# A change to a kernel

A Trainium2 kernel in raw Bass. Each change is traced through the code before it is run; then its result is given, and at the end why.

## The inputs

From the reference program:

~~~python
kernel_name = 'mk_vit_tower_d1_tok_img768_r4_f0a727'
~~~

The reference program's inputs, by name, type and shape:

~~~text
x: float32 [64, 3, 224, 224]
L0_tok_W_lin: float32 [192, 768]
L0_tok_b_lin: float32 [192]
L0_tok_cls_token: float32 [1, 192]
L0_attn_qkv_weight: float32 [576, 192]
L0_attn_proj_weight: float32 [192, 192]
L0_ffn_gate_weight: float32 [8, 192]
L0_ffn_gate_bias: float32 [8]
L0_ffn_w1: float32 [8, 128, 192]
L0_ffn_w2: float32 [8, 192, 128]
L0_ffn_w3: float32 [8, 128, 192]
L0_ffn_sw1: float32 [128, 192]
L0_ffn_sw2: float32 [192, 128]
L0_ffn_sw3: float32 [128, 192]
~~~

## The kernel

This version passes the check below. Parts that the changes do not touch are left out, as marked.

~~~python
from contextlib import ExitStack
import concourse.bass as bass
from concourse import mybir
F32 = mybir.dt.float32
F16 = mybir.dt.float16
ACT = mybir.ActivationFunctionType
ALU = mybir.AluOpType
AX = mybir.AxisListType
IMAGES = 64
CHANNELS, SIDE, GRID = 3, 224, 14
PS = SIDE // GRID
PATCHES = GRID * GRID
TOKENS = PATCHES + 1
PCHUNKS = CHANNELS * PS * PS // 128
TR = 99
SLOTS = 2 * TR
KEYS = (TR - 1, TR)
C = 192
KC = C // 2
HEADS, D = 12, 16
PAIRS = HEADS // 2
QUAD = 4
QUADS = HEADS // QUAD
HS = 64
CHUNKS = HEADS // 2
KSHIFT = D
VB = 32
EXPERTS, INTER = 8, 128
NE = EXPERTS + 1
EGROUPS = 4
TOTAL = IMAGES * TOKENS
LANES = 4
GT = 128 * LANES
FULL = TOTAL // GT
REST = (TOTAL - FULL * GT) // LANES
SX = 64.0
SW = 256.0
SS = SX * SW
SV = 16.0
SQ = 16.0
SA = 64.0
EPS = 1e-5
UNROLL = 8
HB = 8
def reached(value):
    return not isinstance(value, int) or value > 0
def settle(eng, settled):
    eng.sem_inc(settled, 1)
class Index:
    def __init__(self, i, c, unroll=UNROLL, limit=IMAGES):
        self.i, self.c, self.unroll, self.limit = i, c, unroll, limit
    def back(self, d):
        return Index(self.i, self.c - d, self.unroll, self.limit)
    @property
    def known(self):
        return isinstance(self.i, int)
    def active(self):
        return not self.known or 0 <= self.unroll * self.i + self.c < self.limit
    def times(self, per, plus=0):
        return self.i * (self.unroll * per) + (self.c * per + plus)
    def halves(self, per, plus=0):
        return self.i * (self.unroll // 2 * per) + (self.c // 2 * per + plus)
    def quarters(self, per, plus=0):
        return self.i * (self.unroll // 4 * per) + (self.c // 4 * per + plus)
    def mod(self, m):
        return self.c % m
def vit_layer(nc, xp, w_lin, bias_cls, w_qkv, w_proj, w_gate, gate_bias, w13, w2,
              ident, before4, before8, out):
    hidden_dram = nc.dram_tensor("hidden_dram", [IMAGES, TOKENS, C], F32).ap()
    with ExitStack() as ctx:
        def sb(name, shape, dt=F32):
            return ctx.enter_context(nc.sbuf_tensor(name, shape, dt))
        def sem(name):
            return ctx.enter_context(nc.semaphore(name))
        with ExitStack() as passing:
            def sa(name, shape, dt=F32):
                return passing.enter_context(nc.sbuf_tensor(name, shape, dt))
            def stage(name, shape):
                return sa(name, shape)
            def split_pair(name, shape):
                return sb(name + "_hi", shape, F16), sb(name + "_lo", shape, F16)
# ... lines 82 to 135 left out
def phase_a(nc, xp, hidden_dram, sem, bufs):
# ... lines 137 to 148 left out
    with ExitStack() as ctx:
        def ps(name, shape, dt=F32):
            return ctx.enter_context(nc.psum_tensor(name, shape, dt))
# ... lines 152 to 160 left out
        KFIRST = HEADS * HS + KSHIFT
# ... lines 162 to 179 left out
        PIECES = NE + NE // 3 + 1
        FIRST_PIECE = 6
# ... lines 182 to 196 left out
        hln_done, hrstd_done, qkln_done, qkrstd_done = (
            sem("hln_done"), sem("hrstd_done"), sem("qkln_done"), sem("qkrstd_done"))
        def run(step):
            for k in range(IMAGES + 5):
                step(Index(0, k))
        block = ctx.enter_context(nc.Block())
        @block.sync
        def _(sp):
            def load(n):
                q = n.mod(3)
                if reached(n.times(2, -4)):
                    sp.wait_ge(xlo_done, n.times(2, -4))
                sp.dma_start(xin[q][:], xp[n.times(1)]).then_inc(x_in[q], 16)
            def store(n):
                p = n.mod(2)
                sp.wait_ge(h2_done, n.times(1, 1))
                image = hidden_dram[n.times(1)]
                sp.dma_start(image[1:TOKENS].rearrange("(t p) c -> p t c", t=2),
                             h2[p][0:TR - 1, :, :]).then_inc(h2_out[p], 16)
                sp.dma_start(image[0:1], h2[p][TR - 1:TR, 1, :]).then_inc(h2_out[p], 16)
            def load_weight(n):
                tile, dram = weights[n]
                sp.dma_start(tile[:], dram).then_inc(w_loaded[n], 16)
            def step(k):
                if k.c == 2:
                    for n in (W_13, W_2, W_GATE):
                        load_weight(n)
                    for tile, dram in consts_b:
                        sp.dma_start(tile[:], dram).then_inc(consts_b_loaded, 16)
                if k.back(5).active():
                    store(k.back(5))
                if k.back(-3).active():
                    load(k.back(-3))
            load_weight(W_LIN)
            load(Index(0, 0))
            load_weight(W_QKV)
            for tile, dram in consts_a:
                sp.dma_start(tile[:], dram).then_inc(consts_a_loaded, 16)
            load(Index(0, 1))
            load_weight(W_PROJ)
            load(Index(0, 2))
            run(step)
            sp.wait_ge(consts_b_loaded, 16 * len(consts_b))
            for p in range(2):
                sp.wait_ge(h2_out[p], 32 * (IMAGES // 2))
        @block.tensor
        def _(pe):
# ... lines 244 to 274 left out
            def from_xT(outs, t, cols):
                s = slice(t * TR, (t + 1) * TR)
                return products(outs, xT_hi[:, :, s], xT_lo[:, :, s], qkv_hi[:, :, cols], qkv_lo[:, :, cols])
# ... lines 278 to 351 left out
            def step(k):
                n1, n2, n3, n4, n5 = (k.back(d) for d in (1, 2, 3, 4, 5))
                if n4.active():
                    attend(n4, 1)
                if n2.active():
                    if n2.c == 0:
                        pe.wait_ge(consts_a_loaded, 16 * len(consts_a))
                    pe.wait_ge(xnorm_done, n2.times(2, 2))
                    if reached(n2.times(2)):
# ... lines 361 to 401 left out
                if n4.active():
                    o_by_token(n4, 1, n5, n2)
            run(step)
        @block.scalar
        def _(act):
# ... lines 407 to 414 left out
            def mixture_piece(i):
                if i < NE:
                    if i == 0:
                        act.wait_ge(w_loaded[W_13], 16)
                    hi, f = w13_hi[:, :, i], w13_f[:, :, i]
                elif i < NE + NE // 3:
                    if i == NE:
                        act.wait_ge(w_loaded[W_2], 16)
# ... lines 423 to 428 left out
            def xT_out(n):
                act.wait_ge(xT_done, n.times(1, 1))
                if reached(n.times(1)):
                    act.wait_ge(v_done, n.times(1))
                act.activation(xT_hi[:], x_feat, ACT.Copy, scale=SX).then_inc(xThi_done, 1)
            def square(n, t):
                act.wait_ge(qk_done, n.times(2, t + 1))
                if reached(n.times(2, t)):
                    act.wait_ge(qkvar_done, n.times(2, t))
                act.activation(qk_sq[:], qk_ps, ACT.Square, scale=1.0 / SS).then_inc(sq_done, 1)
            def h_rstds(n):
                act.wait_ge(mv_done, n.times(2, 2))
                act.activation(h_lnvar[:], meanvar[:, :, 1], ACT.Ln, bias=eps[0:TR]).then_inc(hln_done, 1)
                act.wait_ge(hln_done, n.times(1, 1))
                act.activation(h_rstd[:], h_lnvar[:], ACT.Exp, scale=-0.5).then_inc(hrstd_done, 1)
            def qk_rstds(n, t):
                act.wait_ge(qkvar_done, n.times(2, t + 1))
                act.activation(qk_lnvar[:], qk_var[:], ACT.Ln, bias=eps_qk[0:TR],
                               scale=(SS / SQ) ** 2 / D).then_inc(qkln_done, 1)
                act.wait_ge(qkln_done, n.times(2, t + 1))
                act.activation(qk_rstd[:], qk_lnvar[:], ACT.Exp, scale=-0.5).then_inc(qkrstd_done, 1)
# ... lines 450 to 455 left out
            def oT_copy(n, quad):
# ... lines 457 to 460 left out
                act.activation(oT[n.mod(2)][:, quad, :], o_quad, ACT.Copy).then_inc(oT_out, 1)
            def exponent(n, quad, two):
                act.wait_ge(sc_done, n.times(QUADS, quad + 1))
                if two == 0:
                    if reached(n.times(QUADS, quad + 1 - QUADS)):
                        act.wait_ge(av_done, n.times(QUADS, quad + 1 - QUADS))
                places = slice(2 * two, 2 * two + 2)
                act.activation(prob[quad][:, places].rearrange("p h m s -> p h (m s)"),
                               ps_sc[0:TR, places, 0:2 * SLOTS], ACT.Exp,
                               scale=D ** -0.5 / (SQ * SQ)).then_inc(exp_done, 1)
            def onT_out(n):
                act.wait_ge(onT_done, n.times(1, 1))
                if reached(n.times(1)):
                    act.wait_ge(proj_done, n.times(1))
                act.activation(onT_hi[:], o_feat, ACT.Copy, scale=SX).then_inc(onThi_done, 1)
            def step(k):
                n1, n2, n3, n4, n5 = (k.back(d) for d in (1, 2, 3, 4, 5))
                if n4.active():
                    exponent(n4, 2, 0)
# ... lines 480 to 509 left out
            attention_weights()
            act.wait_ge(consts_a_loaded, 16 * len(consts_a))
            act.activation(id16[:], id32[:], ACT.Copy).then_inc(id16_set, 1)
            act.wait_ge(consts_set, 1)
            run(step)
        @block.vector
        def _(dve):
            settled = sem("dve_settled_a")
            def remainder(lo, hi, f):
                return dve.scalar_tensor_tensor(out=lo, in0=f, scalar=SW, in1=hi, op0=ALU.mult, op1=ALU.subtract)
            def tailed_split(hi, lo, f, done):
                remainder(lo[:, 0], hi[:, 0], f[:, 0])
                dve.tensor_copy(lo[0:64, 1], hi[0:64, 1])
                dve.memset(lo[64:128, 1], 0.0)
                remainder(hi[64:128, 1], hi[64:128, 1], f[64:128, 1]).then_inc(done, 1)
# ... lines 525 to 541 left out
            def mixture_piece(i):
                dve.wait_ge(piece_hi_done, i + 1)
                if i < NE:
# ... lines 545 to 549 left out
                    remainder(hi[64:128, 1], hi[64:128, 1], f[64:128, 1]).then_inc(pieces_split, 1)
                elif i < NE + NE // 3:
                    three = slice(3 * (i - NE), 3 * (i - NE) + 3)
                    remainder(w2_lo[:, three], w2_hi[:, three], w2_f[:, three]).then_inc(pieces_split, 1)
# ... lines 554 to 565 left out
            def hidden(n):
                q = n.mod(HB)
                if n.c == 0:
                    dve.wait_ge(consts_a_loaded, 16 * len(consts_a))
                    dve.wait_ge(consts_set, 1)
                dve.wait_ge(hid_done, n.times(1, 1))
# ... lines 572 to 594 left out
            def xT_out(n):
                dve.wait_ge(xThi_done, n.times(1, 1))
                dve.scalar_tensor_tensor(out=xT_lo[:], in0=x_feat, scalar=SX, in1=xT_hi[:],
                                         op0=ALU.mult, op1=ALU.subtract).then_inc(xTlo_done, 1)
            def qk_variance(n, t):
                dve.wait_ge(sq_done, n.times(2, t + 1))
                dve.tensor_reduce(qk_var[:], qk_sq[:], AX.X, ALU.add).then_inc(qkvar_done, 1)
# ... lines 602 to 614 left out
            def v_copy(n):
                p = n.mod(2)
                dve.wait_ge(v_done, n.times(1, 1))
                if reached(n.times(QUADS, -QUADS)):
                    dve.wait_ge(av_done, n.times(QUADS, -QUADS))
                own = v[p][:].rearrange("p t h e -> p (t h) e")[:, :, 0:D]
                dve.tensor_scalar(own, ps_hid[0:TR, 0:2 * C].rearrange("p (h d) -> p h d", d=D), 1.0 / SS, None,
                                  ALU.mult).then_inc(v_set, 1)
            def o_out(n, t):
# ... lines 624 to 634 left out
            def onT_out(n):
                dve.wait_ge(onThi_done, n.times(1, 1))
                dve.scalar_tensor_tensor(out=onT_lo[:], in0=o_feat, scalar=SX, in1=onT_hi[:],
                                         op0=ALU.mult, op1=ALU.subtract).then_inc(onTlo_done, 1)
            def residual(n):
                p = n.mod(2)
                dve.wait_ge(proj_done, n.times(1, 1))
                if reached(n.halves(32)):
                    dve.wait_ge(h2_out[p], n.halves(32))
                dve.scalar_tensor_tensor(out=h2[p][:], in0=tok, scalar=1.0 / SS, in1=h[n.mod(HB)][:],
                                         op0=ALU.mult, op1=ALU.add).then_inc(h2_done, 1)
            def step(k):
                n1, n2, n3, n4, n5 = (k.back(d) for d in (1, 2, 3, 4, 5))
                if n5.active():
                    o_out(n5, 1)
# ... lines 650 to 681 left out
                if n1.active():
                    norm_hidden(n1, 1)
                if k.back(-1).active():
                    split(k.back(-1), 0)
                if k.c == 0:
                    attention_weights()
            dve.wait_ge(lin_hi_done, 1)
            remainder(lin_lo[:], lin_hi[:], lin_f[:]).then_inc(lin_split, 1)
            split(Index(0, 0), 0)
            run(step)
            dve.wait_ge(pieces_split, PIECES)
        @block.gpsimd
        def _(pool):
            def load_first(n):
                if reached(n.times(1, -2)):
                    pool.wait_ge(hid_done, n.times(1, -2))
                pool.dma_start(x_hi[n.mod(3)][:], xp[n.times(1)]).then_inc(xhi_in[n.mod(3)], 16)
            for k in range(3):
                load_first(Index(0, k))
            pool.memset(eps[:], EPS)
            pool.memset(minus_half[:], -0.5)
            pool.memset(eps_qk[:], (SS / SQ) ** 2 * EPS)
            for t in range(2):
                pool.memset(qk_strips[t][:], 0.0)
            for p in range(2):
                pool.memset(v[p][:], 0.0).then_inc(v_zeroed, 1)
            pool.wait_ge(v_zeroed, 2)
            for p in range(2):
                last = pool.memset(v[p][:].rearrange("p t h e -> p (t h) e")[:, :, D:D + 1], 1.0)
            last.then_inc(consts_set, 1)
            def strips_of(n, t):
                pool.wait_ge(qknorm_done, n.times(2, t + 1))
                if reached(n.times(4, 2 * t - 2)):
                    pool.wait_ge(qkT_done, n.times(4, 2 * t - 2))
                pool.tensor_copy(high_twice[t], qk_norm[t][:].unsqueeze(2).broadcast_to([TR, 2 * HEADS, 2, D])).then_inc(qkhi_done, 1)
                pool.wait_ge(qkhi_done, n.times(2, t + 1))
                pool.tensor_tensor(low_once[t], qk_norm[t][:].rearrange("p (b h) d -> p b h d", b=2), high_once[t],
                                  ALU.subtract).then_inc(qklo_done, 1)
            for k in range(3, IMAGES + 3):
                if k < IMAGES:
                    load_first(Index(0, k))
                strips_of(Index(0, k - 3), 0)
                strips_of(Index(0, k - 3), 1)
def phase_b(nc, hidden_dram, out, sem, sb, bufs):
    w13_hi, w13_lo, w2_hi, w2_lo, gate_hi, gate_lo, gbias, bef4, bef8, minus_half = (
        bufs[n] for n in "w13_hi w13_lo w2_hi w2_lo gate_hi gate_lo gbias bef4 bef8 minus_half".split())
    with ExitStack() as ctx:
        def ps(name, shape, dt=F32):
            return ctx.enter_context(nc.psum_tensor(name, shape, dt))
        T, E, G = LANES, EXPERTS, EGROUPS
        hin = [sb(f"hin{p}", [128, T, C]) for p in range(3)]
        acc = [sb(f"acc{p}", [128, T, C]) for p in range(2)]
        bstats = sb("bstats", [128, T, 6])
        bmv = sb("bmv", [128, T, 2])
        bvareps = sb("bvareps", [128, T])
        brstd = sb("brstd", [128, T])
        bshift = sb("bshift", [128, T])
        bnorm = sb("bnorm", [128, T, C])
        y_hi = sb("y_hi", [128, T, 256], F16)
        y_lo = sb("y_lo", [128, T, 256], F16)
        yT_hi = [sb(f"yT_hi{p}", [128, 2, GT], F16) for p in range(3)]
        yT_lo = [sb(f"yT_lo{p}", [128, 2, GT], F16) for p in range(3)]
        act1 = [sb(f"act1{p}", [INTER, GT]) for p in range(2)]
        inner = [sb(f"inner{p}", [INTER, GT]) for p in range(3)]
        in_hi = [sb(f"in_hi{p}", [INTER, GT], F16) for p in range(3)]
        in_lo = [sb(f"in_lo{p}", [INTER, GT], F16) for p in range(3)]
        half = sb("half", [128, T, E])
        score = sb("score", [128, T, E])
        biased = sb("biased", [128, T, E])
        gsum = sb("gsum", [128, T, G])
        cmp4 = sb("cmp4", [128, T, G, G])
        eq4 = sb("eq4", [128, T, G, G])
        rank4 = sb("rank4", [128, T, G])
        chosen4 = sb("chosen4", [128, T, G])
        drop4 = sb("drop4", [128, T, G])
        masked = sb("masked", [128, T, E])
        cmp8 = sb("cmp8", [128, T, E, E])
        eq8 = sb("eq8", [128, T, E, E])
        rank8 = sb("rank8", [128, T, E])
        wsel = sb("wsel", [128, T, E])
        den = sb("den", [128, T])
        rden = sb("rden", [128, T])
        comb = [sb(f"comb{p}", [128, T, E]) for p in range(2)]
        ps_h1 = [ps(f"ps_h1{b}", [128, 512]) for b in range(2)]
        ps_h3 = [ps(f"ps_h3{b}", [128, 512]) for b in range(2)]
        ps_y = [ps(f"ps_y{b}", [128, 512]) for b in range(2)]
        ps_gate = ps("ps_gate", [128, 512])
        h_in = [sem(f"h_in{p}") for p in range(3)]
        yT_in = [sem(f"yT_in{p}") for p in range(3)]
        acc_out = [sem(f"acc_out{p}") for p in range(2)]
        gate_done, inner_done, y_done = sem("gate_done"), sem("inner_done"), sem("y_done")
        yhi_done, tanh_done, silu_done, inhi_done = (
            sem("yhi_done"), sem("tanh_done"), sem("silu_done"), sem("inhi_done"))
        bst_done, bmv_done, bnorm_done, ylo_done = (
            sem("bst_done"), sem("bmv_done"), sem("bnorm_done"), sem("ylo_done"))
        route_step, route_done = sem("route_step"), sem("route_done")
        mul_done, inlo_done, acc_done = sem("mul_done"), sem("inlo_done"), sem("acc_done")
        bve_done, brstd_done, bshift_done, bneg_done = (
            sem("bve_done"), sem("brstd_done"), sem("bshift_done"), sem("bneg_done"))
        tokens_in = hidden_dram.rearrange("n t c -> (n t) c")
        tokens_out = out.rearrange("n t c -> (n t) c")
        LAST = FULL
        GROUPS_B = FULL + 1
        def rows_of(g):
            return REST if g.known and g.i * 2 + g.c == LAST else 128
        def full(dram):
            return dram[0:FULL * GT].rearrange("(g p t) c -> g p t c", p=128, t=T)
        def part(dram, g):
            if rows_of(g) == 128:
                return full(dram)[g.times(1)]
            return dram[FULL * GT:TOTAL].rearrange("(p t) c -> p t c", t=T)
        def run(body):
            for g in range(GROUPS_B):
                body(Index(0, g, 2, GROUPS_B))
        block = ctx.enter_context(nc.Block())
        @block.sync
        def _(sp):
            def load(g):
                p = g.mod(3)
                if reached(g.times(2 * NE, 2 - 6 * NE)):
                    sp.wait_ge(acc_done, g.times(2 * NE, 2 - 6 * NE))
                sp.dma_start(hin[p][0:rows_of(g)], part(tokens_in, g)).then_inc(h_in[p], 16)
            def store(g):
                p = g.mod(2)
                sp.wait_ge(acc_done, g.times(2 * NE, 2 * NE))
                sp.dma_start(part(tokens_out, g), acc[p][0:rows_of(g)]).then_inc(acc_out[p], 16)
            def transposes(g, half_no):
                R, p = rows_of(g), g.mod(3)
                sp.wait_ge(ylo_done, g.times(2, half_no + 1))
                if half_no == 0 and reached(g.times(NE, -2 * NE)):
                    sp.wait_ge(inner_done, g.times(NE, -2 * NE))
                for t in (2 * half_no, 2 * half_no + 1):
                    s = slice(t * R, (t + 1) * R)
                    sp.dma_start_transpose(yT_hi[p][:, :, s], y_hi[0:R, t, :]).then_inc(yT_in[p], 16)
                    sp.dma_start_transpose(yT_lo[p][:, :, s], y_lo[0:R, t, :]).then_inc(yT_in[p], 16)
            for g in range(3):
                load(Index(0, g, 2, GROUPS_B))
            for g in range(2):
                transposes(Index(0, g, 2, GROUPS_B), 0)
                transposes(Index(0, g, 2, GROUPS_B), 1)
            def body(g):
                ahead = g.back(-2)
                if g.back(-3).active():
                    load(g.back(-3))
                if ahead.active():
                    transposes(ahead, 0)
                    transposes(ahead, 1)
                store(g)
            run(body)
            sp.wait_ge(acc_out[0], 16 * (FULL // 2 + 1))
            sp.wait_ge(acc_out[1], 16 * (FULL // 2))
        @block.tensor
        def _(pe):
            def gate(g):
                R, p = rows_of(g), g.mod(3)
                pe.wait_ge(yT_in[p], 32 * T * (g.c // 3 + 1))
                if reached(g.times(1)):
                    pe.wait_ge(tanh_done, g.times(1))
                for t in range(T):
                    s = slice(t * R, (t + 1) * R)
                    dst = ps_gate[0:R, t * E:(t + 1) * E]
                    pe.matmul(dst, yT_hi[p][:, 0, s], gate_hi[:, 0], start=True, stop=False)
                    pe.matmul(dst, yT_hi[p][:, 0, s], gate_lo[:, 0], start=False, stop=False)
                    pe.matmul(dst, yT_lo[p][:, 0, s], gate_hi[:, 0], start=False, stop=False)
                    pe.matmul(dst, yT_hi[p][:, 1, s], gate_hi[:, 1], start=False, stop=False)
                    last = pe.matmul(dst, yT_lo[p][:, 1, s], gate_lo[:, 1], start=False, stop=True)
                last.then_inc(gate_done, 1)
            def inner_products(g, e):
                N, p, b = T * rows_of(g), g.mod(3), (g.c + e) % 2
                if reached(g.times(NE, e - 1)):
                    pe.wait_ge(mul_done, g.times(NE, e - 1))
                banks = (ps_h1[b][:, 0:N], ps_h3[b][:, 0:N])
                y_hi, y_lo = yT_hi[p][:, :, 0:N], yT_lo[p][:, :, 0:N]
                for w, bank in enumerate(banks):
                    pe.matmul(bank, w13_hi[:, 0, e, w, :], y_hi[:, 0], start=True, stop=False)
                    pe.matmul(bank, w13_hi[:, 0, e, w, :], y_lo[:, 0], start=False, stop=False)
                    pe.matmul(bank, w13_lo[:, 0, e, w, :], y_hi[:, 0], start=False, stop=False)
                    pe.matmul(bank, w13_hi[:, 1, e, w, :], y_hi[:, 1], start=False, stop=False)
                for w, bank in enumerate(banks):
                    rows = slice(64 * w, 64 * w + 64)
                    last = pe.matmul(bank, w13_lo[rows, 1, e, w, :], y_lo[rows, 1], start=False, stop=True)
                last.then_inc(inner_done, 1)
            def outer_products(g, e):
                R, b = rows_of(g), e % 3
                pe.wait_ge(inlo_done, g.times(NE, e + 1))
                for half_no in range(2):
                    if reached(g.times(2 * NE, 2 * e + half_no - 1)):
                        pe.wait_ge(acc_done, g.times(2 * NE, 2 * e + half_no - 1))
                    for u in range(2):
                        t = 2 * half_no + u
                        s = slice(t * R, (t + 1) * R)
                        dst = ps_y[half_no][0:R, u * C:(u + 1) * C]
                        pe.matmul(dst, in_hi[b][:, s], w2_hi[:, e, :], start=True, stop=False)
                        pe.matmul(dst, in_hi[b][:, s], w2_lo[:, e, :], start=False, stop=False)
                        last = pe.matmul(dst, in_lo[b][:, s], w2_hi[:, e, :], start=False, stop=True)
                    last.then_inc(y_done, 1)
            first = Index(0, 0, 2, GROUPS_B)
            gate(first)
            def body(g):
                following = g.back(-1)
                for e in range(NE):
                    inner_products(g, e)
                    if e > 1:
                        outer_products(g, e - 2)
                    elif g.back(1).active():
                        outer_products(g.back(1), e + NE - 2)
                    if e == 3 and following.active():
                        gate(following)
                if not following.active():
                    outer_products(g, NE - 2)
                    outer_products(g, NE - 1)
            run(body)
        @block.scalar
        def _(act):
            def normalise(g, half_no):
                R, p = rows_of(g), g.mod(3)
                ts = slice(2 * half_no, 2 * half_no + 2)
                act.wait_ge(bneg_done, g.times(1, 1))
                if reached(g.times(2, half_no - 1)):
                    act.wait_ge(ylo_done, g.times(2, half_no - 1))
                for t in (2 * half_no, 2 * half_no + 1):
                    last = act.activation(bnorm[0:R, t, :], hin[p][0:R, t, :], ACT.Identity,
                                          scale=brstd[0:R, t:t + 1], bias=bshift[0:R, t:t + 1])
                last.then_inc(bnorm_done, 1)
                act.wait_ge(bnorm_done, g.times(2, half_no + 1))
                if half_no == 0 and reached(g.times(1)):
                    before = g.back(1)
                    act.wait_ge(yT_in[before.mod(3)], 32 * T * (before.c // 3 + 1))
                act.activation(y_hi[0:R, ts, 0:C], bnorm[0:R, ts, :], ACT.Copy)
                act.activation(y_hi[0:R, ts, C:256], bnorm[0:R, ts, 128:C], ACT.Copy).then_inc(yhi_done, 1)
            def gate_out(g):
                R = rows_of(g)
                act.wait_ge(gate_done, g.times(1, 1))
                act.activation(half[0:R], ps_gate[0:R, 0:T * E].rearrange("p (t e) -> p t e", e=E), ACT.Tanh,
                               scale=0.5 / SS).then_inc(tanh_done, 1)
            def silu(g, e):
                N, b = T * rows_of(g), (g.c + e) % 2
                act.wait_ge(inner_done, g.times(NE, e + 1))
                if reached(g.times(NE, e - 1)):
                    act.wait_ge(mul_done, g.times(NE, e - 1))
                act.activation(act1[b][:, 0:N], ps_h1[b][:, 0:N], ACT.Silu, scale=1.0 / SS).then_inc(silu_done, 1)
            def inner_first(g, e):
                N, b = T * rows_of(g), e % 3
                act.wait_ge(mul_done, g.times(NE, e + 1))
                if reached(g.times(2 * NE, 2 * e - 4)):
                    act.wait_ge(y_done, g.times(2 * NE, 2 * e - 4))
                act.activation(in_hi[b][:, 0:N], inner[b][:, 0:N], ACT.Copy).then_inc(inhi_done, 1)
            first = Index(0, 0, 2, GROUPS_B)
            second = first.back(-1)
            normalise(first, 0)
            normalise(first, 1)
            normalise(second, 0)
            normalise(second, 1)
            gate_out(first)
            def body(g):
                following, ahead = g.back(-1), g.back(-2)
                for e in range(NE):
                    silu(g, e)
                    inner_first(g, e)
                    if e in (5, 6) and ahead.active():
                        normalise(ahead, e - 5)
                    if e == 3 and following.active():
                        gate_out(following)
            run(body)
        @block.vector
        def _(dve):
            settled = sem("dve_settled_b")
            def stats_of(g, half_no):
                R, p = rows_of(g), g.mod(3)
                if half_no == 0:
                    dve.wait_ge(h_in[p], 16 * (g.c // 3 + 1))
                ts = (2 * half_no, 2 * half_no + 1)
                for t in ts:
                    dve.bn_stats(bstats[0:R, t, :], hin[p][0:R, t, :]).then_inc(bst_done, 1)
                dve.wait_ge(bst_done, g.times(T, 2 * half_no + 2))
                settle(dve, settled)
                for t in ts:
                    dve.bn_aggr(bmv[0:R, t, :], bstats[0:R, t, :]).then_inc(bmv_done, 1)
            ROUTE_STEPS = 19
            ROUTE_PARTS = (0, 3, 7, 11, 13, 15, ROUTE_STEPS)
            def route(g, part_no):
                R, p = rows_of(g), g.mod(2)
                r = slice(0, R)
                n = [ROUTE_PARTS[part_no]]
                def then(ins):
                    n[0] += 1
                    ins.then_inc(route_step, 1)
                    dve.wait_ge(route_step, g.times(ROUTE_STEPS, n[0]))
                def ties(values, cmp, eq, before, M):
                    of_j = values[r].unsqueeze(2).broadcast_to([R, T, M, M])
                    of_i = values[r].unsqueeze(3).broadcast_to([R, T, M, M])
                    dve.tensor_tensor(cmp[r], of_j, of_i, ALU.is_gt)
                    then(dve.tensor_tensor(eq[r], of_j, of_i, ALU.is_equal))
                    then(dve.tensor_tensor(eq[r].rearrange("p t i j -> p t (i j)"),
                                           eq[r].rearrange("p t i j -> p t (i j)"),
                                           before[r].rearrange("p i j -> p (i j)").unsqueeze(1)
                                           .broadcast_to([R, T, M * M]), ALU.mult))
                def ranks(cmp, eq, rank):
                    then(dve.tensor_tensor(cmp[r].rearrange("p t i j -> p (t i j)"),
                                           cmp[r].rearrange("p t i j -> p (t i j)"),
                                           eq[r].rearrange("p t i j -> p (t i j)"), ALU.add))
                    then(dve.tensor_reduce(rank[r].rearrange("p t i -> p (t i)"),
                                           cmp[r].rearrange("p t i j -> p (t i) j"), AX.X, ALU.add))
                if part_no == 0:
                    dve.wait_ge(tanh_done, g.times(1, 1))
                    then(dve.tensor_scalar(score[r], half[r], 0.5, 0.5, ALU.mult, ALU.add))
                    then(dve.tensor_tensor(biased[r], score[r], gbias[r], ALU.add))
                    pairs = biased[r].rearrange("p t (g two) -> p t g two", two=2)
                    then(dve.tensor_tensor(gsum[r], pairs[:, :, :, 0], pairs[:, :, :, 1], ALU.add))
                if part_no == 1:
                    ties(gsum, cmp4, eq4, bef4, G)
                    ranks(cmp4, eq4, rank4)
                if part_no == 2:
                    then(dve.tensor_scalar(chosen4[r], rank4[r], 1.5, None, ALU.is_lt))
                    then(dve.tensor_scalar(drop4[r], chosen4[r], 1e30, -1e30, ALU.mult, ALU.add))
                    by_two = [x[r].rearrange("p t g -> p (t g)").unsqueeze(2).broadcast_to([R, T * G, 2])
                              for x in (chosen4, drop4)]
                    in_groups = [x[r].rearrange("p t (g two) -> p (t g) two", two=2) for x in (biased, masked)]
                    then(dve.tensor_tensor(in_groups[1], in_groups[0], by_two[0], ALU.mult))
                    then(dve.tensor_tensor(in_groups[1], in_groups[1], by_two[1], ALU.add))
                if part_no == 3:
                    ties(masked, cmp8, eq8, bef8, E)
                if part_no == 4:
                    ranks(cmp8, eq8, rank8)
                if part_no == 5:
                    then(dve.scalar_tensor_tensor(out=wsel[r], in0=rank8[r], scalar=1.5, in1=score[r],
                                                  op0=ALU.is_lt, op1=ALU.mult))
                    then(dve.tensor_reduce(den[r], wsel[r], AX.X, ALU.add))
                    then(dve.tensor_scalar(den[r], den[r], 1e-6, SS / SX * SA, ALU.add, ALU.mult))
                    then(dve.reciprocal(rden[r], den[r]))
                    dve.tensor_tensor(comb[p][r], wsel[r], rden[r].unsqueeze(2).broadcast_to([R, T, E]),
                                      ALU.mult).then_inc(route_done, 1)
                assert n[0] == ROUTE_PARTS[part_no + 1]
            def multiply(g, e):
                N, b = T * rows_of(g), (g.c + e) % 2
                dve.wait_ge(silu_done, g.times(NE, e + 1))
                if reached(g.times(NE, e - 2)):
                    dve.wait_ge(inlo_done, g.times(NE, e - 2))
                dve.scalar_tensor_tensor(out=inner[e % 3][:, 0:N], in0=ps_h3[b][:, 0:N], scalar=SA / SS,
                                         in1=act1[b][:, 0:N], op0=ALU.mult, op1=ALU.mult).then_inc(mul_done, 1)
            def accumulate(g, e):
                R, p = rows_of(g), g.mod(2)
                if e == 0:
                    dve.wait_ge(route_done, g.times(1, 1))
                    if reached(g.halves(16)):
                        dve.wait_ge(acc_out[p], g.halves(16))
                before = hin[g.mod(3)] if e == 0 else acc[p]
                if reached(g.times(2 * NE, 2 * e)):
                    dve.wait_ge(acc_done, g.times(2 * NE, 2 * e))
                for half_no in range(2):
                    dve.wait_ge(y_done, g.times(2 * NE, 2 * e + half_no + 1))
                    if e < EXPERTS:
                        for u in range(2):
                            t = 2 * half_no + u
                            last = dve.scalar_tensor_tensor(
                                out=acc[p][0:R, t, :], in0=ps_y[half_no][0:R, u * C:(u + 1) * C],
                                scalar=comb[p][0:R, t, e:e + 1], in1=before[0:R, t, :],
                                op0=ALU.mult, op1=ALU.add)
                    else:
                        two = acc[p][0:R, 2 * half_no:2 * half_no + 2, :].rearrange("p t c -> p (t c)")
                        last = dve.scalar_tensor_tensor(out=two, in0=ps_y[half_no][0:R, 0:2 * C],
                                                        scalar=1.0 / (SA * SW), in1=two,
                                                        op0=ALU.mult, op1=ALU.add)
                    last.then_inc(acc_done, 1)
            first = Index(0, 0, 2, GROUPS_B)
            second = first.back(-1)
            for half_no in range(2):
                stats_of(first, half_no)
            dve.wait_ge(bneg_done, 1)
            for half_no in range(2):
                stats_of(second, half_no)
            for part_no in range(4):
                route(first, part_no)
            def body(g):
                following, ahead = g.back(-1), g.back(-2)
                for e in range(NE):
                    multiply(g, e)
                    if e > 1:
                        accumulate(g, e - 2)
                    elif g.back(1).active():
                        accumulate(g.back(1), e + NE - 2)
                    if e < 2:
                        route(g, e + 4)
                    if e in (1, 2) and ahead.active():
                        stats_of(ahead, e - 1)
                    if e in (4, 5, 6) and following.active():
                        route(following, e - 4)
                    if e == 8 and following.active():
                        route(following, 3)
                if not following.active():
                    accumulate(g, NE - 2)
                    accumulate(g, NE - 1)
            run(body)
        @block.gpsimd
        def _(pool):
            settled = sem("pool_settled_b")
            def rstds(g):
                R = rows_of(g)
                pool.wait_ge(bmv_done, g.times(T, T))
                settle(pool, settled)
                pool.tensor_scalar(bvareps[0:R], bmv[0:R, :, 1], EPS, 1.0 / SX ** 2,
                                   ALU.add, ALU.mult).then_inc(bve_done, 1)
                pool.wait_ge(bve_done, g.times(1, 1))
                pool.tensor_tensor(brstd[0:R], bvareps[0:R], minus_half[0:R], ALU.pow).then_inc(brstd_done, 1)
                pool.wait_ge(brstd_done, g.times(1, 1))
                settle(pool, settled)
                pool.tensor_tensor(bshift[0:R], bmv[0:R, :, 0], brstd[0:R], ALU.mult).then_inc(bshift_done, 1)
                pool.wait_ge(bshift_done, g.times(1, 1))
                settle(pool, settled)
                pool.tensor_scalar(bshift[0:R], bshift[0:R], -1.0, None, ALU.mult).then_inc(bneg_done, 1)
            def inner_rest(g, e):
                N, b = T * rows_of(g), e % 3
                pool.wait_ge(inhi_done, g.times(NE, e + 1))
                if e + 1 < NE or g.back(-1).active():
                    pool.wait_ge(silu_done, g.times(NE, e + 2))
                settle(pool, settled)
                pool.tensor_tensor(in_lo[b][:, 0:N], inner[b][:, 0:N], in_hi[b][:, 0:N],
                                   ALU.subtract).then_inc(inlo_done, 1)
            def rest_of(g, half_no):
                R = rows_of(g)
                ts = slice(2 * half_no, 2 * half_no + 2)
                pool.wait_ge(yhi_done, g.times(2, half_no + 1))
                pool.tensor_tensor(y_lo[0:R, ts, 0:C], bnorm[0:R, ts, :], y_hi[0:R, ts, 0:C], ALU.subtract)
                pool.tensor_tensor(y_lo[0:R, ts, C:256], bnorm[0:R, ts, 128:C], y_hi[0:R, ts, C:256],
                                   ALU.subtract).then_inc(ylo_done, 1)
            first, second = Index(0, 0, 2, GROUPS_B), Index(0, 1, 2, GROUPS_B)
            rstds(first)
            rest_of(first, 0)
            rest_of(first, 1)
            rstds(second)
            rest_of(second, 0)
            rest_of(second, 1)
            def body(g):
                for e in range(NE):
                    inner_rest(g, e)
                    if e == 3 and g.back(-2).active():
                        rstds(g.back(-2))
                    if e in (6, 7) and g.back(-2).active():
                        rest_of(g.back(-2), e - 6)
            run(body)
def kernel(x, L0_tok_W_lin, L0_tok_b_lin, L0_tok_cls_token, L0_attn_qkv_weight, L0_attn_proj_weight,
           L0_ffn_gate_weight, L0_ffn_gate_bias, L0_ffn_w1, L0_ffn_w2, L0_ffn_w3, L0_ffn_sw1, L0_ffn_sw2,
           L0_ffn_sw3):
    import numpy as np
    import concourse.bacc as bacc
    from concourse.bass_utils import run_bass_kernel_spmd
    pixels = np.asarray(x).reshape(IMAGES, CHANNELS, GRID, PS, GRID, PS).transpose(0, 1, 3, 5, 2, 4)
    pixels = pixels.reshape(IMAGES, PCHUNKS, 128, PATCHES).transpose(0, 2, 1, 3)
    xp = np.zeros((IMAGES, 128, PCHUNKS, SLOTS), np.float32)
    xp[..., 0:TR] = pixels[..., 0:TR]
    xp[..., TR:SLOTS - 1] = pixels[..., TR - 1:PATCHES]
    def chunked(w, rows):
        w = np.asarray(w).T
        return np.ascontiguousarray(w.reshape(w.shape[0] // rows, rows, w.shape[1]).transpose(1, 0, 2))
    def tailed(w):
        w = np.asarray(w).T
        return np.ascontiguousarray(np.stack([w[0:128], np.concatenate([w[128:C], w[128:C]])], 1))
    bias_cls = np.empty((TR, 2, C), np.float32)
    bias_cls[:] = np.asarray(L0_tok_b_lin)
    bias_cls[TR - 1, 1] = np.asarray(L0_tok_cls_token)[0]
    w1 = np.concatenate([np.asarray(L0_ffn_w1), np.asarray(L0_ffn_sw1)[None]])
    w3 = np.concatenate([np.asarray(L0_ffn_w3), np.asarray(L0_ffn_sw3)[None]])
    w2 = np.concatenate([np.asarray(L0_ffn_w2), np.asarray(L0_ffn_sw2)[None]])
    w13 = tailed(np.stack([w1, w3], 1).reshape(NE * 2 * INTER, C)).reshape(128, 2, NE, 2, INTER)
    gate_bias = np.empty((128, LANES, EXPERTS), np.float32)
    gate_bias[:] = np.asarray(L0_ffn_gate_bias)
    def before(m):
        return np.ascontiguousarray(np.broadcast_to(np.tril(np.ones((m, m), np.float32), -1), (128, m, m)))
    arrays = {
        "xp": xp, "w_lin": chunked(L0_tok_W_lin, 128), "bias_cls": bias_cls,
        "w_qkv": tailed(L0_attn_qkv_weight), "w_proj": tailed(L0_attn_proj_weight),
        "w_gate": tailed(L0_ffn_gate_weight), "gate_bias": gate_bias,
        "w13": np.ascontiguousarray(w13), "w2": np.ascontiguousarray(w2.transpose(2, 0, 1)),
        "ident": np.eye(128, dtype=np.float32), "before4": before(EGROUPS), "before8": before(EXPERTS),
    }
    nc = bacc.Bacc("TRN2", target_bir_lowering=False, num_devices=1)
    ins = [nc.dram_tensor(n, a.shape, F32, kind="ExternalInput").ap() for n, a in arrays.items()]
    out = nc.dram_tensor("out", (IMAGES, TOKENS, C), F32, kind="ExternalOutput").ap()
    vit_layer(nc, *ins, out)
    r = run_bass_kernel_spmd(nc, [arrays], core_ids=[0])
    return r.results[0]["out"]
~~~

## The check

Each version is built for the chip and then run in the instruction-level simulator with its race detector on. The run must end, and the outputs must be finite and agree with the reference within bounds. A version can fail by a data race, a semaphore race, a deadlock, NaN or inf, wrong values, a read of memory that it has not written, or a refusal by the build. The simulator fills memory that was never written with NaN and refuses most reads of bytes that still belong to an earlier tile.

## Change 1, to the kernel above

~~~diff
--- before.py
+++ after.py
@@ -742,9 +742,9 @@
         yT_hi = [sb(f"yT_hi{p}", [128, 2, GT], F16) for p in range(3)]
         yT_lo = [sb(f"yT_lo{p}", [128, 2, GT], F16) for p in range(3)]
         act1 = [sb(f"act1{p}", [INTER, GT]) for p in range(2)]
-        inner = [sb(f"inner{p}", [INTER, GT]) for p in range(3)]
-        in_hi = [sb(f"in_hi{p}", [INTER, GT], F16) for p in range(3)]
-        in_lo = [sb(f"in_lo{p}", [INTER, GT], F16) for p in range(3)]
+        inner = [sb(f"inner{p}", [INTER, GT]) for p in range(4)]
+        in_hi = [sb(f"in_hi{p}", [INTER, GT], F16) for p in range(4)]
+        in_lo = [sb(f"in_lo{p}", [INTER, GT], F16) for p in range(4)]
         half = sb("half", [128, T, E])
         score = sb("score", [128, T, E])
         biased = sb("biased", [128, T, E])
@@ -764,8 +764,8 @@
         comb = [sb(f"comb{p}", [128, T, E]) for p in range(2)]
         ps_h1 = [ps(f"ps_h1{b}", [128, 512]) for b in range(2)]
         ps_h3 = [ps(f"ps_h3{b}", [128, 512]) for b in range(2)]
-        ps_y = [ps(f"ps_y{b}", [128, 512]) for b in range(2)]
-        ps_gate = ps("ps_gate", [128, 512])
+        ps_y = [[ps(f"ps_y{b}{half_no}", [128, 512]) for half_no in range(2)] for b in range(2)]
+        ps_gate = ps_y[0][1][:, 2 * C:512]
         h_in = [sem(f"h_in{p}") for p in range(3)]
         yT_in = [sem(f"yT_in{p}") for p in range(3)]
         acc_out = [sem(f"acc_out{p}") for p in range(2)]
@@ -790,6 +790,11 @@
             if rows_of(g) == 128:
                 return full(dram)[g.times(1)]
             return dram[FULL * GT:TOTAL].rearrange("(p t) c -> p t c", t=T)
+        def two_by_two(own_work, older_work):
+            turns = [(Index(0, g, 2, GROUPS_B), e) for g in range(GROUPS_B) for e in range(NE)]
+            for i in range(0, len(turns) + 2, 2):
+                own, older = turns[i:i + 2], turns[max(i - 2, 0):i]
+                own_work(own, lambda: [older_work(g, e) for g, e in older])
         def run(body):
             for g in range(GROUPS_B):
                 body(Index(0, g, 2, GROUPS_B))
@@ -857,40 +862,40 @@
                     pe.matmul(bank, w13_hi[:, 0, e, w, :], y_lo[:, 0], start=False, stop=False)
                     pe.matmul(bank, w13_lo[:, 0, e, w, :], y_hi[:, 0], start=False, stop=False)
                     pe.matmul(bank, w13_hi[:, 1, e, w, :], y_hi[:, 1], start=False, stop=False)
+            def inner_tails(g, e):
+                N, p, b = T * rows_of(g), g.mod(3), (g.c + e) % 2
+                banks = (ps_h1[b][:, 0:N], ps_h3[b][:, 0:N])
+                y_lo = yT_lo[p][:, :, 0:N]
                 for w, bank in enumerate(banks):
                     rows = slice(64 * w, 64 * w + 64)
                     last = pe.matmul(bank, w13_lo[rows, 1, e, w, :], y_lo[rows, 1], start=False, stop=True)
                 last.then_inc(inner_done, 1)
             def outer_products(g, e):
-                R, b = rows_of(g), e % 3
+                R, b, y = rows_of(g), (NE * g.c + e) % 4, ps_y[(g.c + e) % 2]
                 pe.wait_ge(inlo_done, g.times(NE, e + 1))
                 for half_no in range(2):
-                    if reached(g.times(2 * NE, 2 * e + half_no - 1)):
-                        pe.wait_ge(acc_done, g.times(2 * NE, 2 * e + half_no - 1))
+                    if reached(g.times(2 * NE, 2 * e + half_no - 3)):
+                        pe.wait_ge(acc_done, g.times(2 * NE, 2 * e + half_no - 3))
                     for u in range(2):
                         t = 2 * half_no + u
                         s = slice(t * R, (t + 1) * R)
-                        dst = ps_y[half_no][0:R, u * C:(u + 1) * C]
+                        dst = y[half_no][0:R, u * C:(u + 1) * C]
                         pe.matmul(dst, in_hi[b][:, s], w2_hi[:, e, :], start=True, stop=False)
                         pe.matmul(dst, in_hi[b][:, s], w2_lo[:, e, :], start=False, stop=False)
                         last = pe.matmul(dst, in_lo[b][:, s], w2_hi[:, e, :], start=False, stop=True)
                     last.then_inc(y_done, 1)
             first = Index(0, 0, 2, GROUPS_B)
             gate(first)
-            def body(g):
-                following = g.back(-1)
-                for e in range(NE):
+            def turn(own, older_products):
+                for g, e in own:
                     inner_products(g, e)
-                    if e > 1:
-                        outer_products(g, e - 2)
-                    elif g.back(1).active():
-                        outer_products(g.back(1), e + NE - 2)
-                    if e == 3 and following.active():
-                        gate(following)
-                if not following.active():
-                    outer_products(g, NE - 2)
-                    outer_products(g, NE - 1)
-            run(body)
+                for g, e in own:
+                    inner_tails(g, e)
+                older_products()
+                for g, e in own:
+                    if e == 3 and g.back(-1).active():
+                        gate(g.back(-1))
+            two_by_two(turn, outer_products)
         @block.scalar
         def _(act):
             def normalise(g, half_no):
@@ -921,10 +926,10 @@
                     act.wait_ge(mul_done, g.times(NE, e - 1))
                 act.activation(act1[b][:, 0:N], ps_h1[b][:, 0:N], ACT.Silu, scale=1.0 / SS).then_inc(silu_done, 1)
             def inner_first(g, e):
-                N, b = T * rows_of(g), e % 3
+                N, b = T * rows_of(g), (NE * g.c + e) % 4
                 act.wait_ge(mul_done, g.times(NE, e + 1))
-                if reached(g.times(2 * NE, 2 * e - 4)):
-                    act.wait_ge(y_done, g.times(2 * NE, 2 * e - 4))
+                if reached(g.times(2 * NE, 2 * e - 6)):
+                    act.wait_ge(y_done, g.times(2 * NE, 2 * e - 6))
                 act.activation(in_hi[b][:, 0:N], inner[b][:, 0:N], ACT.Copy).then_inc(inhi_done, 1)
             first = Index(0, 0, 2, GROUPS_B)
             second = first.back(-1)
@@ -933,16 +938,20 @@
             normalise(second, 0)
             normalise(second, 1)
             gate_out(first)
-            def body(g):
-                following, ahead = g.back(-1), g.back(-2)
-                for e in range(NE):
+            def turn(own, _):
+                for g, e in own:
                     silu(g, e)
+                for g, e in own:
                     inner_first(g, e)
-                    if e in (5, 6) and ahead.active():
-                        normalise(ahead, e - 5)
+                for g, e in own:
+                    following, ahead = g.back(-1), g.back(-2)
                     if e == 3 and following.active():
                         gate_out(following)
-            run(body)
+                    if e == 5 and ahead.active():
+                        normalise(ahead, 0)
+                    if e == 6 + g.c % 2 and ahead.active():
+                        normalise(ahead, 1)
+            two_by_two(turn, inner_first)
         @block.vector
         def _(dve):
             settled = sem("dve_settled_b")
@@ -1013,14 +1022,14 @@
                                       ALU.mult).then_inc(route_done, 1)
                 assert n[0] == ROUTE_PARTS[part_no + 1]
             def multiply(g, e):
-                N, b = T * rows_of(g), (g.c + e) % 2
+                N, b, q = T * rows_of(g), (g.c + e) % 2, (NE * g.c + e) % 4
                 dve.wait_ge(silu_done, g.times(NE, e + 1))
-                if reached(g.times(NE, e - 2)):
-                    dve.wait_ge(inlo_done, g.times(NE, e - 2))
-                dve.scalar_tensor_tensor(out=inner[e % 3][:, 0:N], in0=ps_h3[b][:, 0:N], scalar=SA / SS,
+                if reached(g.times(NE, e - 3)):
+                    dve.wait_ge(inlo_done, g.times(NE, e - 3))
+                dve.scalar_tensor_tensor(out=inner[q][:, 0:N], in0=ps_h3[b][:, 0:N], scalar=SA / SS,
                                          in1=act1[b][:, 0:N], op0=ALU.mult, op1=ALU.mult).then_inc(mul_done, 1)
             def accumulate(g, e):
-                R, p = rows_of(g), g.mod(2)
+                R, p, y = rows_of(g), g.mod(2), ps_y[(g.c + e) % 2]
                 if e == 0:
                     dve.wait_ge(route_done, g.times(1, 1))
                     if reached(g.halves(16)):
@@ -1034,12 +1043,12 @@
                         for u in range(2):
                             t = 2 * half_no + u
                             last = dve.scalar_tensor_tensor(
-                                out=acc[p][0:R, t, :], in0=ps_y[half_no][0:R, u * C:(u + 1) * C],
+                                out=acc[p][0:R, t, :], in0=y[half_no][0:R, u * C:(u + 1) * C],
                                 scalar=comb[p][0:R, t, e:e + 1], in1=before[0:R, t, :],
                                 op0=ALU.mult, op1=ALU.add)
                     else:
                         two = acc[p][0:R, 2 * half_no:2 * half_no + 2, :].rearrange("p t c -> p (t c)")
-                        last = dve.scalar_tensor_tensor(out=two, in0=ps_y[half_no][0:R, 0:2 * C],
+                        last = dve.scalar_tensor_tensor(out=two, in0=y[half_no][0:R, 0:2 * C],
                                                         scalar=1.0 / (SA * SW), in1=two,
                                                         op0=ALU.mult, op1=ALU.add)
                     last.then_inc(acc_done, 1)
@@ -1050,28 +1059,21 @@
             dve.wait_ge(bneg_done, 1)
             for half_no in range(2):
                 stats_of(second, half_no)
-            for part_no in range(4):
+            for part_no in range(5):
                 route(first, part_no)
-            def body(g):
-                following, ahead = g.back(-1), g.back(-2)
-                for e in range(NE):
+            def turn(own, older_sums):
+                for g, e in own:
                     multiply(g, e)
-                    if e > 1:
-                        accumulate(g, e - 2)
-                    elif g.back(1).active():
-                        accumulate(g.back(1), e + NE - 2)
-                    if e < 2:
-                        route(g, e + 4)
+                older_sums()
+                for g, e in own:
+                    following, ahead = g.back(-1), g.back(-2)
+                    if e == 0:
+                        route(g, 5)
                     if e in (1, 2) and ahead.active():
                         stats_of(ahead, e - 1)
-                    if e in (4, 5, 6) and following.active():
+                    if e > 3 and following.active():
                         route(following, e - 4)
-                    if e == 8 and following.active():
-                        route(following, 3)
-                if not following.active():
-                    accumulate(g, NE - 2)
-                    accumulate(g, NE - 1)
-            run(body)
+            two_by_two(turn, accumulate)
         @block.gpsimd
         def _(pool):
             settled = sem("pool_settled_b")
@@ -1090,10 +1092,8 @@
                 settle(pool, settled)
                 pool.tensor_scalar(bshift[0:R], bshift[0:R], -1.0, None, ALU.mult).then_inc(bneg_done, 1)
             def inner_rest(g, e):
-                N, b = T * rows_of(g), e % 3
+                N, b = T * rows_of(g), (NE * g.c + e) % 4
                 pool.wait_ge(inhi_done, g.times(NE, e + 1))
-                if e + 1 < NE or g.back(-1).active():
-                    pool.wait_ge(silu_done, g.times(NE, e + 2))
                 settle(pool, settled)
                 pool.tensor_tensor(in_lo[b][:, 0:N], inner[b][:, 0:N], in_hi[b][:, 0:N],
                                    ALU.subtract).then_inc(inlo_done, 1)
@@ -1116,8 +1116,10 @@
                     inner_rest(g, e)
                     if e == 3 and g.back(-2).active():
                         rstds(g.back(-2))
-                    if e in (6, 7) and g.back(-2).active():
-                        rest_of(g.back(-2), e - 6)
+                    if e == 6 and g.back(-2).active():
+                        rest_of(g.back(-2), 0)
+                    if e == 7 + g.c % 2 and g.back(-2).active():
+                        rest_of(g.back(-2), 1)
             run(body)
 def kernel(x, L0_tok_W_lin, L0_tok_b_lin, L0_tok_cls_token, L0_attn_qkv_weight, L0_attn_proj_weight,
            L0_ffn_gate_weight, L0_ffn_gate_bias, L0_ffn_w1, L0_ffn_w2, L0_ffn_w3, L0_ffn_sw1, L0_ffn_sw2,
~~~

### Trace

1. Hunks in order.
   - `inner`, `in_hi`, `in_lo`: 3 to 4 slots.
   - PSUM: `ps_y` becomes 2x2 banks, and `ps_gate` becomes columns 384:512 of `ps_y[0][1]`.
   - `two_by_two` pairs the turns, with the older pair behind.
   - PE: `inner_tails` is split out; `outer_products` gets slot `(NE*g.c+e)%4`, bank `(g.c+e)%2` and an `acc_done` wait with -3.
   - ACT: `inner_first` slot and `y_done` wait with -6; the body is now turns; `normalise` is moved.
   - DVE: `multiply` slot and `inlo_done` wait with -3; `accumulate` bank; route parts moved.
   - Pool: slot; one `silu_done` wait removed; `rest_of` half 1 moved.

2. Turn list. TOTAL = 64*197 = 12608, FULL = 24, GROUPS_B = 25, so there are 225 turns. With i = 0, `older` is `turns[0:0]`, empty. With i = 2, own is turns 2,3 and older is 0,1. With i = 224, own is turn 224 and older is 222,223. With i = 226, own is empty and older is `turns[224:226]`, one turn. Each turn is served once in each role.

3. Slots of `inner`. `multiply` number n = 9g+e writes slot n%4, last read by `inner_rest` n-4, whose completion brings `inlo_done` to n-3. The wait is `g.times(NE, e - 3)` = n-3. For n = 4 it waits for 1. ACT's read of the slot precedes that pool instruction through `inhi_done`. Closed.

4. Slots of `in_hi` and `in_lo`. `outer_products` n-4 raises `y_done` to 2(n-4)+2 = 2n-6, and `inner_first` waits for exactly that. Pool writes `in_lo` after `inhi_done` n+1, so it inherits the wait. The pool read of `in_hi` n-4 is covered through `mul_done`, by step 3.

5. Banks of the y products. The parity of n equals (g+e)%2, because 9 is odd, so at a group boundary 8 to 0 the bank still alternates. The previous accumulate on a given bank and half is n-2, which raises `acc_done` to 2(n-2)+half+1 = 2n+half-3. The PE wait matches. That covers y against y only.

6. Does the shared gate bank stay ordered against the DVE reader? Bytes first: `dst = ps_gate[0:R, t * E:(t + 1) * E]` covers columns 384..415 of `ps_y[0][1]`, while y uses 0..383, so no bytes overlap. The Trainium skill's PSUM page nevertheless makes the hazard bank x quadrant, disjoint columns included: a TensorE write beside a VectorE read raises `PSUM_COLLISION`.
   Take i = 2, g = 0. PE issues inner products 2,3, tails 2,3, `outer_products` 0 and 1, then `gate(1)`. Turn 0 has parity 0, so its second half is in `ps_y[0][1]`. DVE reads it in `accumulate(0,0)`, half 1, after `y_done` 2.
   Waits before `gate(1)`: `outer_products(0,1)` gives 2*1+0-3 = -1 and 2*1+1-3 = 0, and `reached` drops both. It also waits for `inlo_done` 2. The gate itself waits for `yT_in[1]` at 128 and `tanh_done` at 1, both met from the preamble's work. None of them follows any accumulate, since `acc_done` starts with DVE's `older_sums()` of this very turn. So the PE write of `gate(1)` and the DVE read of `ps_y[0][1]` have no order.

7. Might another chain supply it? In turn i = 2, `inner_products` 3 waits for `mul_done` 2, from DVE's turn i = 0. That precedes the accumulate rather than following it. The next PE wait that names it is `outer_products(0,2)`, half 1, at `acc_done` 2, issued after the gate. Nothing closes it.

8. Do they meet in time? After the tails, ACT runs two `silu` of 512 columns and DVE two multiplies before `accumulate(0,0)`. PE meanwhile has 24 products of width 192, then the gate's 20 small products. By the cycle formulas the multiplies end roughly 2 us after the tails, about when PE reaches the gate, and half 1 is read shortly afterwards. An actual overlap is plausible, besides the missing order.

9. Middle trip, odd g = 1: index 12 is (1,3), so own is (1,3),(1,4) and older is (1,1),(1,2). Bank set 0 holds (1,1), whose accumulate half 1 raises `acc_done` to 22. `outer_products(1,2)` half 1 waits for 18+4+1-3 = 20. `gate(2)` is again short of it. The fault repeats at each gate after the first.

10. ACT against PE on the same bank: `gate_out(1)` reads after `gate_done` 2. PE then runs inner products 4,5 and `outer_products(0,2)` into set 0. Its waits are `inlo_done` 3 and `acc_done` 1, 2. ACT increments `inhi_done` 3 before it issues `gate_out(1)`, so `inlo_done` 3 proves nothing about the tanh read, and `tanh_done` 2 is waited for only by a later gate. This is a second unordered pair, although many products lie between.

11. First gate: `gate(first)` writes before any outer product, and ACT's `gate_out(first)` precedes `inner_first(0,0)` on its FIFO. Does that order the first y write? `outer_products(0,0)` waits for `inlo_done` 1, and `inner_first(0,0)` waits for `mul_done`, reached after `silu(0,0)`. ACT is strict FIFO, so the tanh read comes first in any realistic run.

12. Deadlock. DVE turn i accumulates i-2 and i-1, needing `y_done` 2i. PE product i-1 needs `inlo_done` i, which ACT and pool supply from the previous turn, and `acc_done` at most 2i-4, also earlier. ACT `inner_first` i+1 needs `y_done` 2i-4. For odd g the turn (3,4) has `route(following, 0)` waiting for tanh; gate and `gate_out` in that turn need of DVE only work already issued. No cycle is found.

13. Pool: for even g, `normalise` half 1 comes in turn (6,7) and `rest_of` at e = 7; for odd g they come in turn (7,8) and at e = 8. Half 0: turn (4,5) or (5,6), then e = 6. Each follows its producer. The removed `silu_done` wait guarded no operand of the subtract: `inhi_done` orders both `inner` and `in_hi`.

14. Route: parts 0..4 run at e = 4..8 and part 5 at e = 0. In the turn holding (g,8),(g+1,0) the loop runs part 4 before part 5. `accumulate(g,0)` comes a turn later. The count assertions are unchanged and hold.

15. Split tails: both pairs of h1/h3 banks are open together, but each accumulation group has its own bank, so `start=True` clears no other. Likewise the gate's `start=True` clears bits in `ps_y[0][1]` only after the y groups there are finished, so values are safe. PSUM: 2+2+4 = 8 banks, which fits. SBUF grows by 2+1+1 = 4 KiB per partition; the full total cannot be formed with `vit_layer` partly left out.

16. Weighing. Slots, turns, routes and waits otherwise hold. The fault met first is step 6: PE's `gate(1)` writes the bank that DVE reads in `accumulate(0,0)` half 1, with no ordering wait; step 10 gives a second pair. The forecast is a race reported as a PSUM bank conflict. The residual doubt is whether disjoint columns of one bank are reported.

Verdict before the run: it fails with a data race (chance of passing: 13 in 100).

### Result

The version failed with a data race.

~~~text
PsumBankConflict: PSUM bank conflict (core 0): DVE READ(ps_y01) and the earlier PE WRITE(ps_y01) both use PSUM bank 5, partitions 0-31, and nothing orders them: the earlier instruction is PE instruction #9821 and engine DVE is only synchronized with PE instructions through #9800.
Prior Instruction I-20735 :  PE Matmult out=[dt.float32@ps_y01_set+392:[[512, 128], [1, 8]]] in=[dt.float16@gate_hi_set+8:[[16, 128], [1, 8]], dt.float16@yT_hi1_set+640:[[1024, 128], [1, 128]]] start_tensor_calc=False stop_tensor_calc=False tile_size=(128, 128) tile_position=(0, 0) 
Current Instruction I-28888 : DVE TensorScalarPtr wait:S[y_done]>=2 out=[dt.float32@acc0_set+384:[[768, 128], [1, 192]]] in=[dt.float32@ps_y01_set:[[512, 128], [1, 192]], dt.float32@comb0_set+16:[[32, 128], [1, 1]], dt.float32@hin0_set+384:[[768, 128], [1, 192]]] op0=AluOpType.mult reverse0=False op1=AluOpType.add reverse1=False apply_transpose=False is_tensor_scalar_addr=False is_scalar_tensor_tensor=True is_tensor_tensor_scan=False negate_second_output=False 
~~~

## Trying a fix

Step 6 found it, and steps 9 and 10 its repeats: PE #9821 is a `gate(1)` product into `ps_y01`, bank 5, and DVE, waiting for `y_done` 2, knows PE only through #9800. The gate must follow the older sums, and later even-bank products the tanh read.

~~~diff
--- before.py
+++ after.py
@@ -841,4 +841,6 @@
                 R, p = rows_of(g), g.mod(3)
                 pe.wait_ge(yT_in[p], 32 * T * (g.c // 3 + 1))
+                if reached(g.times(2 * NE, 4 - 2 * NE)):
+                    pe.wait_ge(acc_done, g.times(2 * NE, 4 - 2 * NE))
                 if reached(g.times(1)):
                     pe.wait_ge(tanh_done, g.times(1))
@@ -873,4 +875,6 @@
             def outer_products(g, e):
                 R, b, y = rows_of(g), (NE * g.c + e) % 4, ps_y[(g.c + e) % 2]
+                if (g.c + e) % 2 == 0:
+                    pe.wait_ge(tanh_done, min(g.c + (2 if e > 1 else 1), GROUPS_B))
                 pe.wait_ge(inlo_done, g.times(NE, e + 1))
                 for half_no in range(2):
~~~

`gate(1)` waits for `acc_done` 4 and `gate(2)` for 22, each covering the last sum from set 0. Later products into set 0 wait for the tanh, so the next sums follow it too. The new risk is a deadlock: DVE issues the awaited sums before `route(following, 0)`, and ACT's tanh needs nothing from PE's next turn, so no cycle appears. The left-out lines of `vit_layer` and the unfinished first run keep some doubt. Chance of passing: 88 in 100.

The patched version passed the check.

The run shows the gate's bank ordered both ways and no deadlock; the patched version was not run on a chip. It cures the fault, but gives up overlap: PE holds the gate, and all it issues next, for older sums. `acc_done` 4 exceeds the 2 that `gate(1)` needs, and the `tanh_done` 1 wait is redundant. "steps 9 and 10 its repeats" is false of step 10, a second pair: ACT's read against PE's later write.

## Why change 1 failed

The rule that decides the case, in the Trainium skill's PSUM page and the message, is bank by quadrant, not bytes. Before the change `ps_gate` had a bank of its own, so its `tanh_done` wait was enough. In `ps_y[0][1]` the gate also has to follow DVE's reads, and later products have to follow ACT's. A chip can raise `PSUM_COLLISION` and return wrong data when the accesses overlap; that overlap was not run.

The trace in hindsight. Step 6 decided it, with the exact pair. Step 9 recounts correctly.

Step 10 is false in "`tanh_done` 2 is waited for only by a later gate": DVE's `route(1, 0)` waits for it too, in the turn with own (0,4),(0,5), after that turn's sums. It orders nothing before `outer_products(0,2)`, so the second fault stands in the failing version, where the run stopped at the first. The patched version lacks it.

Step 11 rested on "in any realistic run"; a closing chain is `route(first, 0)`, `mul_done` 1, `inhi_done` 1, `inlo_done` 1.

Step 8's timing was an estimate; the message shows missing order, not overlap. The result settles step 16's doubt: disjoint columns of one bank are reported.

To carry over. When a PSUM tile moves into spare columns of another tile's bank, check every writer and reader of both tiles against each other by bank and quadrant, since waits written for separate banks need not order them.
